# A change to a kernel

A Trainium2 kernel in Tile for eight cores. Each change is traced through the code before it is run; then its result is given, and at the end why.

## The reference

~~~python
import numpy as np
import jax
import jax.numpy as jnp
def _softmax(x, axis=-1):
    return jax.nn.softmax(x, axis=axis)
def _gelu(x):
    return jax.nn.gelu(x, approximate=True)
def _silu(x):
    return jax.nn.silu(x)
def _sigmoid(x):
    return jax.nn.sigmoid(x)
def _layernorm(x, axis=-1, eps=1e-05):
    m = jnp.mean(x, axis=axis, keepdims=True)
    v = jnp.var(x, axis=axis, keepdims=True)
    return (x - m) / jnp.sqrt(v + eps)
def _scatter_add(tgt, idx, src, axis=0):
    return tgt.at[idx].add(src)
def _segment_sum(src, seg, n):
    return jax.ops.segment_sum(src, seg, n)
kernel_name = 'mk_seq_postln_d1_jaxref_r8_2de4f1'
def setup_float32(seed: int=0):
    np.random.seed(seed)
    _w = jnp.asarray
    def _L0_attn_setup():
        import jax, jax.numpy as jnp
        import numpy as np
        B, S, D = (8, 512, 128)
        H, DK, DV, L = (8, 64, 64, 32)
        key = jax.random.key(0)
        ks = jax.random.split(key, 6)
        x = jax.random.normal(ks[0], (B, S, D), dtype=jnp.float32)
        sd = 1.0 / np.sqrt(D)
        Wq = jax.random.normal(ks[1], (D, H * DK), dtype=jnp.float32) * sd
        Wk = jax.random.normal(ks[2], (D, H * DK), dtype=jnp.float32) * sd
        Wv = jax.random.normal(ks[3], (D, H * DV), dtype=jnp.float32) * sd
        betas = jax.random.normal(ks[4], (1, H, 1, DV), dtype=jnp.float32)
        Wo = jax.random.normal(ks[5], (H * DV, D), dtype=jnp.float32) * (1.0 / np.sqrt(H * DV))
        return {'x': x, 'Wq': Wq, 'Wk': Wk, 'Wv': Wv, 'betas': betas, 'Wo': Wo}
    _L0_attn_in = _L0_attn_setup()
    def _L0_ffn_setup():
        import jax, jax.numpy as jnp
        import numpy as np
        B, S, H, F, E = (4, 256, 128, 512, 8)
        key = jax.random.key(0)
        ks = jax.random.split(key, 8)
        s = 1.0 / np.sqrt(H)
        sf = 1.0 / np.sqrt(F)
        return {'x': jax.random.normal(ks[0], (B, S, H), jnp.float32), 'wr': jax.random.uniform(ks[1], (H, E), jnp.float32, -s, s), 'br': jax.random.uniform(ks[2], (E,), jnp.float32, -s, s), 'w1': jax.random.uniform(ks[3], (E, H, F), jnp.float32, -s, s), 'b1': jax.random.uniform(ks[4], (E, F), jnp.float32, -s, s), 'w2': jax.random.uniform(ks[5], (E, F, H), jnp.float32, -sf, sf), 'b2': jax.random.uniform(ks[6], (E, H), jnp.float32, -sf, sf)}
    _L0_ffn_in = _L0_ffn_setup()
    _d = {'L0_attn_x': _L0_attn_in['x'], 'L0_attn_Wq': _L0_attn_in['Wq'], 'L0_attn_Wk': _L0_attn_in['Wk'], 'L0_attn_Wv': _L0_attn_in['Wv'], 'L0_attn_betas': _L0_attn_in['betas'], 'L0_attn_Wo': _L0_attn_in['Wo'], 'L0_ffn_wr': _L0_ffn_in['wr'], 'L0_ffn_br': _L0_ffn_in['br'], 'L0_ffn_w1': _L0_ffn_in['w1'], 'L0_ffn_b1': _L0_ffn_in['b1'], 'L0_ffn_w2': _L0_ffn_in['w2'], 'L0_ffn_b2': _L0_ffn_in['b2']}
    _x0 = _d['L0_attn_x']
    _d['L0_attn_x'] = jax.random.normal(jax.random.fold_in(jax.random.key(0), 1), (1, 2048, 128), dtype=_x0.dtype)
    del _x0
    return _d
def reference_float32(L0_attn_x, L0_attn_Wq, L0_attn_Wk, L0_attn_Wv, L0_attn_betas, L0_attn_Wo, L0_ffn_wr, L0_ffn_br, L0_ffn_w1, L0_ffn_b1, L0_ffn_w2, L0_ffn_b2):
    def _L0_attn_ref(x, Wq, Wk, Wv, betas, Wo):
        import jax, jax.numpy as jnp
        import numpy as np
        B, S, D = (8, 512, 128)
        H, DK, DV, L = (8, 64, 64, 32)
        b, s, d = x.shape
        n_seq = s // L
        xs = x.reshape(b, n_seq, L, d)
        def proj(W, dh):
            p = xs @ W
            return p.reshape(b, n_seq, L, H, dh).transpose(1, 0, 3, 2, 4)
        q = proj(Wq, DK)
        k = proj(Wk, DK)
        v = proj(Wv, DV)
        scale = 1.0 / np.sqrt(DK)
        gate = jax.nn.sigmoid(betas)
        mem0 = jnp.zeros((b, H, DK, DV), dtype=x.dtype)
        z0 = jnp.ones((b, H, DK, 1), dtype=x.dtype) / DK
        def step(carry, inp):
            mem, z = carry
            q_s, k_s, v_s = inp
            sq = jax.nn.elu(q_s) + 1.0
            att_mem = sq @ mem / (sq @ z)
            sk = jax.nn.elu(k_s) + 1.0
            mem = mem + jnp.einsum('bhlk,bhlv->bhkv', sk, v_s)
            z = z + sk.sum(axis=-2, keepdims=True).transpose(0, 1, 3, 2)
            att_dot = jax.nn.softmax(jnp.einsum('bhik,bhjk->bhij', q_s, k_s) * scale, axis=-1)
            att = att_dot @ v_s
            att = gate * att_mem + (1.0 - gate) * att
            return ((mem, z), att)
        _, outs = jax.lax.scan(step, (mem0, z0), (q, k, v))
        out = outs.transpose(1, 0, 3, 2, 4).reshape(b, s, H * DV)
        return out @ Wo
    def _L0_ffn_ref(x, wr, br, w1, b1, w2, b2):
        import jax, jax.numpy as jnp
        import numpy as np
        B, S, H, F, E = (4, 256, 128, 512, 8)
        scores = jnp.einsum('bsh,he->bse', x, wr) + br
        expert_id = jnp.argmax(scores, axis=-1)
        h = jnp.einsum('bsh,ehf->ebsf', x, w1) + b1[:, None, None, :]
        h = jax.nn.gelu(h, approximate=False)
        y = jnp.einsum('ebsf,efh->ebsh', h, w2) + b2[:, None, None, :]
        one_hot = jax.nn.one_hot(expert_id, E, dtype=x.dtype)
        out = jnp.einsum('ebsh,bse->bsh', y, one_hot)
        return out
    x = L0_attn_x
    x = _layernorm(x + _L0_attn_ref(x, L0_attn_Wq, L0_attn_Wk, L0_attn_Wv, L0_attn_betas, L0_attn_Wo), axis=-1)
    x = _layernorm(x + _L0_ffn_ref(x, L0_ffn_wr, L0_ffn_br, L0_ffn_w1, L0_ffn_b1, L0_ffn_w2, L0_ffn_b2), axis=-1)
    return x
_drawn_inputs = setup_float32
def setup_float32(seed=0):
    import zlib
    import numpy as np
    out = dict(_drawn_inputs(seed))
    spreads = {}
    factors = {'L0_ffn_b1': 3.144}
    for name, (base, spread) in spreads.items():
        noise = np.random.default_rng([zlib.crc32(name.encode()), seed]).standard_normal(out[name].shape)
        drawn = base * np.exp(spread * noise) if base else spread * noise
        out[name] = jnp.asarray(drawn.astype(out[name].dtype))
    for name, factor in factors.items():
        out[name] = (out[name] * factor).astype(out[name].dtype)
    return out
def setup_inputs():
    return {k: jnp.asarray(v).astype(jnp.bfloat16) for k, v in setup_float32(0).items()}
def reference(**inputs):
    out = reference_float32(**{k: v.astype(jnp.float32) for k, v in inputs.items()})
    return jax.tree.map(lambda v: v.astype(jnp.bfloat16), out)
~~~

## The kernel

This version passes the check below. Parts that the changes do not touch are left out, as marked.

~~~python
import numpy as np
import ml_dtypes
import concourse.bass as bass
from concourse import mybir
BF = mybir.dt.bfloat16
F32 = mybir.dt.float32
U32 = mybir.dt.uint32
AF = mybir.ActivationFunctionType
ALU = mybir.AluOpType
AX = mybir.AxisListType
def input_shard_spec():
    return {"L0_attn_x": (None, ("core_a", "core_b", "hbm"), None)}
CAP = 64
def _consts():
    p = np.arange(128)
    ident = np.eye(128, dtype=np.float32)
    cen = np.concatenate([ident - 1.0 / 128.0, np.zeros((128, 8), np.float32), np.full((128, 4), 1.0 / 128.0, np.float32)], axis=1)
    p4 = 4.0 ** np.arange(8)
# ... lines 19 to 25 stand in the diff
    z0[:, :, 64] = 1.0 / 64.0
    win = np.zeros((128, 15, 128), np.float32)
    win[:, 8:] = ident[:, None, :]
    bf = ml_dtypes.bfloat16
    misc = np.concatenate([cen, z0.reshape(128, 260), small, lower], axis=1)
    return misc.astype(bf), stab.astype(bf), blk.astype(bf), win.reshape(128, 1920).astype(bf)
def kernel(tc, ins, outs):
    nc = tc.nc
    x, out = ins["L0_attn_x"], outs[0]
    c_misc, c_k, c_blk, c_win = _consts()
    d_misc = nc.inline_tensor(c_misc, name="cst_misc")
    d_k = nc.inline_tensor(c_k, name="cst_k")
    d_blk = nc.inline_tensor(c_blk, name="cst_blk")
    d_win = nc.inline_tensor(c_win, name="cst_win")
    PE = nc.tensor
    V = nc.vector
    S = nc.scalar
    G = nc.gpsimd
    SY = nc.sync
    with tc.sbuf_pool(name="sb", bufs=1) as sb, tc.psum_pool(name="ps", bufs=1) as ps, tc.manual_schedule():
        PS = ps.tile([128, 4096], F32, offset=0, name="PS")
        def R(b, c0, n):
            return PS[:, b * 512 + c0:b * 512 + c0 + n]
        def RB(b, c0, n):
            return R(b, c0, n // 2).bitcast(BF)
        def R2(b, c0, n):
            return PS[:, b * 512:b * 512 + 1024].rearrange("p (r f) -> p r f", r=2)[:, :, c0:c0 + n]
        def T(shape, name, dt=BF):
            return sb.tile(shape, dt, name=name)
        def T2(shape, name, dt=BF):
            return [sb.tile(shape, dt, name=f"{name}{t}") for t in range(2)]
        xt = T([128, 2, 128], "xt")
        wq = T([128, 512], "wq")
        wk = T([128, 512], "wk")
        wv = T([128, 512], "wv")
        wo = T([128, 4, 128], "wo")
        bet = T([128, 4], "bet")
        wr = T([128, 8], "wr")
        brb = T([128, 8], "brb")
        w1 = T([128, 8, 512], "w1")
        w2 = T([128, 8, 512], "w2")
        b1p = T([128, 512], "b1p")
        b2p = T([128, 128], "b2p")
        idt = T([128, 128], "idt")
        misc = T([128, 560], "misc")
        stab = T([128, 512], "stab")
        blk = T([128, 512], "blk")
        dg = T([128, 8, 128], "dg")
        ident = idt[:]
        cen = misc[:, 0:128]
        cmat = misc[:, 0:136]
        z0 = misc[:, 140:400]
# ... lines 78 to 84 stand in the diff
        S.dma_start(out=wv[:], in_=ins["L0_attn_Wv"][:, :])
        SY.dma_start(out=wq[:], in_=ins["L0_attn_Wq"][:, :])
        SY.dma_start(out=bet[:], in_=ins["L0_attn_betas"][0, :, 0, :].rearrange("(c r) d -> (r d) c", r=2))
        SY.dma_start(out=wo[:], in_=ins["L0_attn_Wo"][:, :].rearrange("(c p) f -> p c f", p=128))
        SY.dma_start(out=wr[:], in_=ins["L0_ffn_wr"][:, :])
        SY.dma_start(out=misc[:], in_=d_misc[:, :])
        S.preload_act_table_set("natural_log_exp_and_others")
        inv = T([128, 128], "inv")
        zer = T([128, 260], "zer")
        vg = T2([128, 8, 65], "vg")
        V.memset(inv[:], 1.0 / 128.0)
        ones = T([128, 128], "ones")
        V.memset(ones[:], 1.0)
        V.memset(zer[:], 0.0)
        for t in range(2):
            V.memset(vg[t][:, :, 64:65], 1.0)
        G.memset(idt[:], 0.0)
        G.affine_select(out=idt[:], in_=idt[:], pattern=[[-1, 128]], compare_op=ALU.not_equal, fill=1.0, base=0, channel_multiplier=1)
        pid = G.partition_id()
        G.dma_start(out=dg[:].rearrange("p a b -> p (a b)"), in_=d_win[:, bass.ds(pid * 128, 1024)])
        G.memset(b1p[:], 0.0)
        G.memset(b2p[:], 0.0)
        G.memset(blk[:], 0.0)
        SY.dma_start(out=stab[:], in_=d_k[:, :])
        SY.dma_start(out=blk[0:8, :], in_=d_blk[:, :])
        SY.dma_start(out=brb[:], in_=ins["L0_ffn_br"][:].partition_broadcast(128))
        SY.dma_start(out=b1p[0:8, :], in_=ins["L0_ffn_b1"][:, :])
        SY.dma_start(out=b2p[0:8, :], in_=ins["L0_ffn_b2"][:, :])
        w1d = ins["L0_ffn_w1"][:, :, :].rearrange("e d f -> d e f")
        w2d = ins["L0_ffn_w2"][:, :, :].rearrange("e (p c) h -> p e (c h)", c=4)
        ones4 = ones[:].unsqueeze(1).to_broadcast([128, 4, 128])
# ... lines 116 to 118 left out
        def warm(b, c0, k):
            for _ in range(k):
                PE.matmul(R(b, c0, 252).rearrange("p (a f) -> p a f", a=2), inv[:], ones[:, 0:126].unsqueeze(1).to_broadcast([128, 2, 126]), start=False, stop=False, skip_group_check=True)
        def addone(b):
            PE.matmul(R(b, 0, 512).rearrange("p (a f) -> p a f", a=4), inv[:], ones4, start=True, stop=False, skip_group_check=True)
        TK = [slice(0, 128), slice(128, 256)]
        def f4(ap):
            return ap.rearrange("p (a f) -> p a f", a=4)
        fill(7, 2)
        addone(2)
        addone(3)
        for t in range(2):
            PE.transpose(RB(0, 64 * t, 128), xt[:, t, :], ident)
        xT = T([128, 256], "xT")
        V.tensor_copy(xT[:], RB(0, 0, 256))
        sk = T2([128, 512], "sk")
        ek = T2([128, 512], "ek")
        for t in range(2):
            PE.matmul(R(2 + t, 0, 512), xT[:, TK[t]], wk[:], start=False, stop=True, skip_group_check=True)
        for t in range(2):
            PE.matmul(R(4 + t, 0, 512), xT[:, TK[t]], wv[:], start=True, stop=True)
        def v3(t):
            return R(4 + t, 0, 512).rearrange("p (h d) -> p h d", h=8)
        for t in range(2):
            S.activation(ek[t][:], R(2 + t, 0, 512), AF.Exp, bias=-1.0)
            V.scalar_tensor_tensor(sk[t][:], ek[t][:], 1.0, R(2 + t, 0, 512), ALU.min, ALU.max)
        for t in range(2):
            S.activation(vg[t][:, :, 0:64], v3(t), AF.Copy)
        kT = T2([128, 4, 128], "kT")
        qT = T2([128, 4, 128], "qT")
        eq = T2([128, 4, 128], "eq")
        sqT = T2([128, 4, 128], "sqT")
        def proj_k(t):
# ... lines 152 to 171 stand in the diff
        copy_q(0)
        exp_q(0)
        gt2 = T([128, 2, 4], "gt2", F32)
        gate = gt2[:, 0]
        gat1 = gt2[:, 1]
        clo = T([128, 8], "clo")
        woT = T([128, 4, 128], "woT")
        wof = T([128, 4, 128], "wof", F32)
        wsm = T([128, 4, 9], "wsm", F32)
        woat = T([128, 2, 4, 136], "woat")
        wolt = T([128, 2, 4, 8], "wolt")
        grt = T([128, 2, 4, 8], "grt", F32)
        woa = [woat[:, 0], woat[:, 1]]
        wol = [wolt[:, 0], wolt[:, 1]]
        def gates():
            S.activation(gate, bet[:], AF.Exp, scale=-1.0)
        def gates2(i):
            if i == 0:
                V.tensor_scalar(gate, gate, 1.0, None, ALU.add)
            elif i == 1:
                V.reciprocal(gate, gate)
            else:
                V.tensor_scalar(gat1, gate, -1.0, 1.0, ALU.mult, ALU.add)
        def wo_tr():
            for c in range(4):
                PE.transpose(RB(7, 64 * c, 128), wo[:, c, :], ident)
        def wr_mm():
            PE.matmul(R(6, 260, 8), cen, wr[:], start=True, stop=True)
        def wr_hi():
            V.tensor_copy(misc[:, 128:136], R(6, 260, 8))
        def wr_lo():
            V.tensor_tensor(clo[:], R(6, 260, 8), misc[:, 128:136], ALU.subtract)
        def wo_copy():
            S.activation(woT[:], RB(7, 0, 512).rearrange("p (a f) -> p a f", a=4), AF.Copy)
        def wo_mul():
            for c in range(4):
                o = R(6, 272 + c * 16, 9)
                PE.matmul(o, woT[:, c, :], misc[:, 128:137], start=True, stop=False, skip_group_check=True)
                PE.matmul(o[:, 0:8], woT[:, c, :], clo[:], start=False, stop=True, skip_group_check=True)
        def wo_f():
            S.activation(wsm[:], R(6, 272, 64).rearrange("p (a f) -> p a f", a=4)[:, :, 0:9], AF.Copy)
        def wo_gate():
            G.tensor_tensor(wof[:], wo[:], wsm[:, :, 8:9].to_broadcast([128, 4, 128]), ALU.subtract)
            G.tensor_tensor(woa[1][:, :, 0:128], wof[:], gat1.unsqueeze(2).to_broadcast([128, 4, 128]), ALU.mult)
            for k in range(2):
                G.tensor_tensor(grt[:, k], wsm[:, :, 0:8], gt2[:, k].unsqueeze(2).to_broadcast([128, 4, 8]), ALU.mult)
            G.tensor_copy(woat[:, :, :, 128:136], grt[:])
            G.tensor_tensor(wolt[:], grt[:], woat[:, :, :, 128:136], ALU.subtract)
            G.tensor_tensor(woa[0][:, :, 0:128], wof[:], gate.unsqueeze(2).to_broadcast([128, 4, 128]), ALU.mult)
        def hs(h):
            return slice(64 * (h % 2), 64 * (h % 2) + 64)
        def tot():
            for h in range(8):
                f = 65 * (h // 2)
                for t in range(2):
                    PE.matmul(R(6, f, 65)[hs(h), :], sk[t][:, h * 64:h * 64 + 64], vg[t][:, h, :], start=(t == 0), stop=(t == 1))
        def tot0():
            for h in range(8):
                PE.matmul(R(7, 65 * (h // 2), 65)[hs(h), :], sk[0][:, h * 64:h * 64 + 64], vg[0][:, h, :], start=True, stop=True)
        tb = T2([128, 130], "tb")
        t0b = T([128, 4, 65], "t0b")
        every = T2([128, 8, 130], "every")
        fin = T2([128, 128], "fin")
        allo = T2([64, 8, 2, 128], "allo")
        def scores(t):
            for pr in range(4):
                for s in range(4):
                    for par in range(2):
                        r = slice(64 * par, 64 * par + 64)
# ... lines 241 to 247 stand in the diff
                    pr = h // 2
                    PE.matmul(R(sbk[t][pr // 2], 195 * (pr % 2) + 65 * (s - 1), 65)[hs(h), :], sk[t][0:32 * s, h * 64:h * 64 + 64], vg[t][0:32 * s, h, :], start=True, stop=True)
        def copy_states(t, half, e):
            o = stb[t][:, 2 * half:2 * half + 2].rearrange("p a s f -> p (a s f)")
            i = R(sbk[t][half], 0, 390)
            if e == "A":
                S.activation(o, i, AF.Copy)
            else:
                V.tensor_copy(o, i)
        mx = T2([128, 2, 4], "mx", F32)
        sd = T2([128, 2, 4, 32], "sd", F32)
        P = T2([128, 2, 4, 32], "P")
        Pn = T2([128, 2, 4, 32], "Pn")
        PT = T2([128, 2, 4, 32], "PT")
        sm = T2([128, 2, 4], "sm", F32)
        def sm_max(t):
            v = R2(4, 128 * t, 128).rearrange("p r (a k) -> p r a k", a=4)
            V.tensor_reduce(mx[t][:], v, AX.X, ALU.max)
        def sm_sub(t):
            v = R2(4, 128 * t, 128).rearrange("p r (a k) -> p r a k", a=4)
            V.tensor_tensor(sd[t][:], v, mx[t][:].unsqueeze(3).to_broadcast([128, 2, 4, 32]), ALU.subtract)
        def sm_exp(t):
            S.activation(P[t][:], sd[t][:], AF.Exp, scale=0.125)
        def sm_sum(t):
            V.tensor_reduce(sm[t][:], P[t][:], AX.X, ALU.add)
        def sm_rec(t):
            V.reciprocal(sm[t][:], sm[t][:])
        def sm_mul(t, e):
            e.tensor_tensor(Pn[t][:], P[t][:], sm[t][:].unsqueeze(3).to_broadcast([128, 2, 4, 32]), ALU.mult)
# ... lines 277 to 293 stand in the diff
            b0, b1 = nbk[t]
            v = PS[:].rearrange("p (b f) -> p b f", b=8)[:, b0:b1 + 1:b1 - b0, 0:260]
            return v.rearrange("p r (a k) -> p r a k", a=4)
        def mem_local(t):
            for par in range(2):
                r = slice(64 * par, 64 * par + 64)
                if t == 0:
                    PE.matmul(nv(t, par)[0:32, :], sqT[t][r, 0, 0:32], zer[r, :], start=True, stop=False, skip_group_check=True)
                else:
                    for pr in range(4):
                        PE.matmul(nv(t, par, 65 * pr, 65), sqT[t][r, pr, :], t0b[r, pr, :], start=(pr == 0), stop=False, skip_group_check=True)
            for pr in range(4):
                for s in (1, 2, 3):
                    for par in range(2):
                        r = slice(64 * par, 64 * par + 64)
                        q0 = slice(32 * s, 32 * s + 32)
                        PE.matmul(nv(t, par, 65 * pr, 65)[q0, :], sqT[t][r, pr, q0], stb[t][r, pr, s - 1, :], start=(t == 0 and pr == 0), stop=False, skip_group_check=True)
        mp = T2([128, 2, 65], "mp")
        mbk = (6, 7)
        def copy_mp(i):
            V.tensor_copy(mp[i][:].rearrange("p a f -> p (a f)"), R(mbk[i], 0, 130))
        def prior(i):
            o = R(mbk[i], 0, 130)
# ... lines 317 to 327 stand in the diff
        jk = T2([128, 128], "jk")
        var = T2([128, 1], "var", F32)
        rstd = T2([128, 1], "rstd", F32)
        lg = T2([128, 8], "lg", F32)
# ... lines 332 to 341 stand in the diff
        def att_rec(t):
            v = nv2(t)
            V.reciprocal(rm[t][:], v[:, :, :, 64])
        def att_mul(t):
# ... lines 346 to 352 stand in the diff
            PE.matmul(r[:, 128:136], xT[:, TK[t]], clo[:], start=False, stop=False, skip_group_check=True)
        def proj_w(t, k, last):
            for c in range(4):
# ... lines 356 to 370 stand in the diff
                V.tensor_copy(o, p)
        def n1_sq(t):
            S.activation(jk[t][:], rp(t)[:, 0:128], AF.Square, scale=float(128 ** -0.5), accum_out=var[t][:])
        def n1_rs(t):
            S.activation(var[t][:], var[t][:], AF.Ln, bias=1e-5)
            S.activation(rstd[t][:], var[t][:], AF.Exp, scale=-0.5)
        def n1_x(t):
            S.activation(x1[t][:], rp(t)[:, 0:128], AF.Copy, scale=rstd[t][:])
        def rd_lg(t):
            V.scalar_tensor_tensor(lg[t][:], rp(t)[:, 128:136], rstd[t][:, 0:1], brb[:], ALU.mult, ALU.add)
        def rd_max(t):
# ... lines 382 to 413 stand in the diff
        def copy_xm(i, e):
            o, p = xm[:, 4 * i:4 * i + 4, :].rearrange("p a f -> p (a f)"), R(4 + i, 0, 256)
            if e == "A":
                S.activation(o, p, AF.Copy)
            else:
                V.tensor_copy(o, p)
        def d_tr(t):
            for c in range(4):
                PE.transpose(RB(6, 256 * t + 64 * c, 128), D[t][:, 128 * c:128 * c + 128], ident)
        def copy_DT(t):
            V.tensor_copy(DT[t][:], f4(RB(6, 256 * t, 512)))
        w1v = w1[:].rearrange("p e (f c) -> p e c f", c=4)
        b1v = b1p[:].rearrange("p (f c) -> p c f", c=4)
        w2v = w2[:].rearrange("p e (c h) -> p e c h", c=4)
        g = T([128, 4, 512], "g")
        hbk = (2, 3, 1, 0)
        def up_b(fc):
            PE.matmul(R(hbk[fc], 0, 512), b1v[:, fc, :], blk[:], start=True, stop=False, skip_group_check=True)
        def up(fc):
            for e in range(8):
                PE.matmul(R(hbk[fc], 64 * e, 64), w1v[:, e, fc, :], xm[:, e, :], start=False, stop=(e == 7), skip_group_check=True)
        def gelu(fc):
            S.activation(g[:, fc, :], R(hbk[fc], 0, 512), AF.Gelu)
        def yv(pr):
            return R(4 + pr // 2, 128 * (pr % 2), 128)
        def down_b():
            for pr in range(4):
                PE.matmul(yv(pr), blk[:, 128 * pr:128 * pr + 128], b2p[:], start=(pr % 2 == 0), stop=False, skip_group_check=True)
        def down(fc):
            for e in range(8):
                PE.matmul(yv(e // 2)[hs(e), :], g[:, fc, 64 * e:64 * e + 64], w2v[:, e, fc, :], start=False, stop=(fc == 3), skip_group_check=True)
        ym = T([128, 4, 128], "ym")
        def copy_y(i, e):
            o, p = ym[:, 2 * i:2 * i + 2, :].rearrange("p a f -> p (a f)"), R(4 + i, 0, 256)
            if e == "A":
                S.activation(o, p, AF.Copy)
            else:
                V.tensor_copy(o, p)
        def rs(t):
            return R(7 if t == 0 else hbk[0], 0, 128)
        def res(t):
            PE.matmul(rs(t), ident, x1[t][:], start=True, stop=False, skip_group_check=True)
        def unsort(t, i):
            for c in (2 * i, 2 * i + 1):
                PE.matmul(rs(t), DT[t][:, c, :], ym[:, c, :], start=False, stop=(c == 3), skip_group_check=True)
# ... lines 459 to 491 stand in the diff
        r2 = T2([128, 1], "r2", F32)
        def n2_st(t):
            V.bn_stats(st6[t][:], rs(t))
            V.bn_aggr(mv[t][:], st6[t][:])
        def n2_rs(t):
            S.activation(lv[t][:], mv[t][:, 1:2], AF.Ln, bias=1e-5)
            S.activation(r2[t][:], lv[t][:], AF.Exp, scale=-0.5)
        def n2_out(t):
            V.tensor_scalar(fin[t][:], rs(t), mv[t][:, 0:1], r2[t][:, 0:1], ALU.subtract, ALU.mult)
        with tc.collective(replica_groups=[list(range(8))], shared_outs=[every[0][:], every[1][:], allo[0][:], allo[1][:]], sems=4) as cc:
            def gather(t):
                inc = cc.remote_dma_broadcast_einops(allo[t][:], fin[t][:], remote_sem=cc.sems[2 + t], repeat="R (p u) f -> S p R u f", sizes={"u": 2})
                cc.wait_inc(cc.sems[2 + t], inc, acquire=[allo[t][:]])
            def store(t):
                SY.dma_start(out=out[0].rearrange("(r t p u) f -> p t r (u f)", r=8, t=2, p=64)[:, t], in_=allo[t][:].rearrange("p r u f -> p r (u f)"))
            wo_tr()
            gates()
            tot()
            for i in range(2):
                tbi = V.tensor_copy(tb[i][:], R(6, 130 * i, 130))
                inc = cc.remote_dma_broadcast_einops(every[i][:], tb[i][:], remote_sem=cc.sems[i], repeat="R p f -> S p R f")
                cc.wait_inc(cc.sems[i], inc, acquire=[every[i][:]])
            for di in (SY.dma_start(out=w1[:, 0:4], in_=w1d[:, 0:4]),
                       SY.dma_start(out=w1[:, 4:8], in_=w1d[:, 4:8]),
                       SY.dma_start(out=w2[:, 0:4], in_=w2d[:, 0:4]),
# ... lines 517 to 612 stand in the diff
            up_b(1)
            rd_max(1)
            route(0)
# ... lines 616 to 626 stand in the diff
            route(1)
            copy_xm(0, "A")
            copy_xm(1, "V")
            d_tr(1)
            res(0)
            overflow()
            up(0)
            gelu(0)
            down_b()
# ... lines 636 to 659 stand in the diff
            n2_out(0)
            gather(0)
            n2_rs(1)
            n2_out(1)
            gather(1)
            store(0)
            store(1)
~~~

## The check

Each version is built for the chip and then run in the instruction-level simulator with its race detector on. The run must end, and the outputs must be finite and agree with the reference within bounds. A version can fail by a data race, a semaphore race, a deadlock, NaN or inf, wrong values, a read of memory that it has not written, or a refusal by the build. The simulator fills memory that was never written with NaN and refuses most reads of bytes that still belong to an earlier tile. Tile gives a tile its slot at its first write; tiles of one tag take their slots in the order in which the code first writes them, while other ready work may be reordered; a deadlock over slots is found when the kernel is built. The race detector takes semaphore waits and drains, with what follows from them, as order. Queue order serves between TensorE's matmuls and transposes, except in the row-tile case below; on another engine it does not order a compute instruction's write after an earlier compute instruction's read, whatever the distance. It also counts as data races, when nothing orders them, two engines on one PSUM bank and 32-partition quadrant, reads included; two matmuls from different row tiles of one tiling mode into one bank and quadrant; and two Pool instructions in which different Q7 cores both read or both write the same 16 partitions, the cores being counted from each operand's start partition. A wait on an engine's compute instruction covers its earlier compute instructions. Most reads of SBUF or PSUM bytes last written under another tensor's name are refused, padding included.

## Change 1, to the kernel above

~~~diff
--- before.py
+++ after.py
@@ -19,7 +19,7 @@
     slots = (128.0 + np.arange(64))[None, :] * p4[:, None]
     slots[:, CAP:] = -1.0
     stab = np.broadcast_to(slots.reshape(1, 512), (128, 512))
-    small = np.broadcast_to(np.concatenate([np.arange(8.0), p4, 128.0 * p4, CAP * p4])[None, :], (128, 32))
+    small = np.broadcast_to(np.concatenate([np.arange(8.0), p4, np.full(16, 128.0)])[None, :], (128, 32))
     lower = np.where(p[:, None] < p[None, :], 1.0, 0.0)
     blk = np.where(np.arange(8)[:, None] == np.arange(512)[None, :] // 64, 1.0, 0.0)
     z0 = np.zeros((128, 4, 65), np.float32)
@@ -78,7 +78,6 @@
         iota = misc[:, 400:408]
         p4 = misc[:, 408:416]
         base = misc[:, 416:424]
-        lim = misc[0:1, 424:432]
         lower = misc[:, 432:560]
         SY.dma_start(out=xt[:], in_=x[0].rearrange("(t p) f -> p t f", p=128))
         S.dma_start(out=wk[:], in_=ins["L0_attn_Wk"][:, :])
@@ -152,20 +151,20 @@
             for pr in range(4):
                 PE.matmul(R(1, pr * 128, 128), wk[:, pr * 128:pr * 128 + 128], xT[:, TK[t]], start=True, stop=True)
         def proj_q(t):
-            addone(0)
+            addone(t)
             for pr in range(4):
-                PE.matmul(R(0, pr * 128, 128), wq[:, pr * 128:pr * 128 + 128], xT[:, TK[t]], start=False, stop=(pr == 3), skip_group_check=True)
+                PE.matmul(R(t, pr * 128, 128), wq[:, pr * 128:pr * 128 + 128], xT[:, TK[t]], start=False, stop=(pr == 3), skip_group_check=True)
         def copy_k(t):
             if t == 0:
                 V.tensor_copy(kT[t][:], f4(R(1, 0, 512)))
             else:
                 S.activation(kT[t][:], f4(R(1, 0, 512)), AF.Copy)
         def copy_q(t):
-            S.activation(qT[t][:], f4(R(0, 0, 512)), AF.Copy, bias=-1.0)
+            S.activation(qT[t][:], f4(R(t, 0, 512)), AF.Copy, bias=-1.0)
         def exp_q(t):
-            S.activation(eq[t][:], f4(R(0, 0, 512)), AF.Exp, bias=-1.0)
+            S.activation(eq[t][:], f4(R(t, 0, 512)), AF.Exp, bias=-1.0)
         def sq(t):
-            V.scalar_tensor_tensor(sqT[t][:], eq[t][:], 1.0, f4(R(0, 0, 512)), ALU.min, ALU.max)
+            V.scalar_tensor_tensor(sqT[t][:], eq[t][:], 1.0, f4(R(t, 0, 512)), ALU.min, ALU.max)
         proj_k(0)
         proj_q(0)
         copy_k(0)
@@ -241,7 +240,7 @@
                         q0 = slice(32 * s, 32 * s + 32)
                         PE.matmul(R(4 + par, 128 * t + 32 * pr, 32)[q0, :], qT[t][r, pr, q0], kT[t][r, pr, q0], start=True, stop=True)
         stb = T2([128, 4, 3, 65], "stb")
-        sbk = ((2, 3), (1, 6))
+        sbk = ((2, 3), (0, 0))
         def states(t, half):
             for s in (3, 2, 1):
                 for h in range(4 * half, 4 * half + 4):
@@ -277,17 +276,21 @@
         def sm_tr(t):
             V.transpose(PT[t][:].rearrange("p r a k -> p (r a k)"), Pn[t][:].rearrange("p r a k -> p (r a k)"))
         asT = T2([128, 4, 4, 32], "asT")
-        abk = ((4, 5, 7, 1), (2, 3, 1, 0))
+        abk = ((2, 3, 4, 5), (2, 3, 4, 5))
         def seg_att(t):
             for h in range(8):
                 for s in range(4):
                     r = slice(32 * s, 32 * s + 32)
                     PE.matmul(R(abk[t][s], 32 * (h // 2), 32)[hs(h), :], vg[t][r, h, 0:64], PT[t][r, h % 2, h // 2, :], start=True, stop=True)
-        def copy_as(t, s0, n):
+        def copy_as(t, s0, n, e):
             b = abk[t][s0]
             i = PS[:, b * 512:(b + n) * 512].rearrange("p (s f) -> p s f", s=n)[:, :, 0:128]
-            S.activation(asT[t][:, :, s0:s0 + n].rearrange("p c s q -> p s c q"), i.rearrange("p s (c q) -> p s c q", c=4), AF.Copy)
-        nbk = ((2, 3), (4, 5))
+            o, i = asT[t][:, :, s0:s0 + n].rearrange("p c s q -> p s c q"), i.rearrange("p s (c q) -> p s c q", c=4)
+            if e == "A":
+                S.activation(o, i, AF.Copy)
+            else:
+                V.tensor_copy(o, i)
+        nbk = ((2, 3), (6, 7))
         def nv(t, par, c0=0, n=260):
             return R(nbk[t][par], c0, n)
         def nv2(t):
@@ -317,11 +320,11 @@
             PE.matmul(o, ident, z0[:, 0:130], start=True, stop=False)
             for r8 in range(8):
                 PE.matmul(o, dg[:, 7 - r8, :], every[i][:, r8, :], start=False, stop=(r8 == 7))
-        def mem_prior(t):
-            for pr in range(4):
+        def mem_prior(t, i):
+            for pr in (2 * i, 2 * i + 1):
                 for par in range(2):
                     r = slice(64 * par, 64 * par + 64)
-                    PE.matmul(nv(t, par, 65 * pr, 65), sqT[t][r, pr, :], mp[pr // 2][r, pr % 2, :], start=False, stop=(pr == 3), skip_group_check=True)
+                    PE.matmul(nv(t, par, 65 * pr, 65), sqT[t][r, pr, :], mp[i][r, pr % 2, :], start=False, stop=(pr == 3), skip_group_check=True)
         att = T2([128, 4, 2, 64], "att")
         rm = T2([128, 2, 4], "rm", F32)
         am = T2([128, 4, 128], "am")
@@ -332,10 +335,10 @@
         x1 = T2([128, 128], "x1")
         m8 = T2([128, 8], "m8", F32)
         i8 = T2([128, 8], "i8", U32)
-        fi = T2([128, 1], "fi", F32)
         D = T2([128, 512], "D")
         DT = T2([128, 4, 128], "DT")
-        ohs = T2([128, 8], "ohs")
+        oh = T2([128, 8], "oh")
+        ow = T2([128, 8], "ow")
         junk = T2([128, 8], "junk", F32)
         slot = T2([128, 1], "slot", F32)
         xm = T([128, 8, 64], "xm")
@@ -346,7 +349,7 @@
             v = nv2(t)
             V.tensor_tensor(att[t][:].rearrange("p a r d -> p r a d"), v[:, :, :, 0:64], rm[t][:].unsqueeze(3).to_broadcast([128, 2, 4, 64]), ALU.mult)
         def rp(t):
-            return R(7 if t == 0 else 6, 0, 136)
+            return R(1 if t == 0 else 6, 0, 136)
         def proj_x(t):
             r = rp(t)
             PE.matmul(r, xT[:, TK[t]], cmat, start=True, stop=False, skip_group_check=True)
@@ -356,15 +359,11 @@
                 a = asT[t][:, c].rearrange("p s q -> p (s q)") if k == 1 else am[t][:, c, :]
                 PE.matmul(rp(t), a, woa[k][:, c, :], start=False, stop=False, skip_group_check=True)
                 PE.matmul(rp(t)[:, 128:136], a, wol[k][:, c, :], start=False, stop=(last and c == 3), skip_group_check=True)
-        tbk = ((2, 2), (4, 5))
         def att_tr(t):
             for c in range(4):
-                PE.transpose(RB(tbk[t][c // 2], 64 * (c % 2 if t else c), 128), att[t][:, c].rearrange("p b d -> p (b d)"), ident)
-        def copy_am(t, i, e):
-            if t == 0:
-                o, p = am[t][:], RB(2, 0, 512).rearrange("p (a f) -> p a f", a=4)
-            else:
-                o, p = am[t][:, 2 * i:2 * i + 2], RB(tbk[t][i], 0, 256).rearrange("p (a f) -> p a f", a=2)
+                PE.transpose(RB(0, 256 * t + 64 * c, 128), att[t][:, c].rearrange("p b d -> p (b d)"), ident)
+        def copy_am(t, i, n, e):
+            o, p = am[t][:, i:i + n], RB(0, 256 * t + 64 * i, 128 * n).rearrange("p (a f) -> p a f", a=n)
             if e == "A":
                 S.activation(o, p, AF.Copy)
             else:
@@ -382,32 +381,28 @@
             V.max(m8[t][:], lg[t][:])
         def rd_idx(t):
             V.max_index(i8[t][:], m8[t][:], lg[t][:])
-        def rd_fi(t):
-            V.tensor_copy(fi[t][:], i8[t][:, 0:1])
-        def rd_ohs(t):
-            V.scalar_tensor_tensor(ohs[t][:], iota, fi[t][:, 0:1], p4, ALU.is_equal, ALU.mult)
+        def rd_oh(t):
+            V.tensor_tensor(oh[t][:], iota, i8[t][:, 0:1].to_broadcast([128, 8]), ALU.is_equal)
+        def rd_ow(t):
+            V.tensor_tensor(ow[t][:], oh[t][:], p4, ALU.mult)
         def rank(t):
             o = R(7, 256 + 8 * t, 8)
             PE.matmul(o, ident, base, start=True, stop=False, skip_group_check=True)
             if t == 1:
-                PE.matmul(o, ones[:], ohs[0][:], start=False, stop=False, skip_group_check=True)
-            PE.matmul(o, lower, ohs[t][:], start=False, stop=True, skip_group_check=True)
+                PE.matmul(o, ones[:], oh[0][:], start=False, stop=False, skip_group_check=True)
+            PE.matmul(o, lower, oh[t][:], start=False, stop=True, skip_group_check=True)
         def rd_slot(t):
-            V.scalar_tensor_tensor(junk[t][:], iota, fi[t][:, 0:1], R(7, 256 + 8 * t, 8), ALU.is_equal, ALU.mult, accum_out=slot[t][:])
+            V.scalar_tensor_tensor(junk[t][:], ow[t][:], 1.0, R(7, 256 + 8 * t, 8), ALU.mult, ALU.mult, accum_out=slot[t][:])
         def rd_D(t, sl):
             V.tensor_scalar(D[t][:], stab[:], sl[t][:, 0:1], None, ALU.is_equal)
         def count():
             for t in range(2):
-                PE.matmul(R(7, 272, 8), ones[:], ohs[t][:], start=(t == 0), stop=(t == 1), skip_group_check=True)
-        over = T([1, 8], "over", F32)
-        nover = T([1, 1], "nover", F32)
+                PE.matmul(R(7, 272, 8), ones[:], oh[t][:], start=(t == 0), stop=(t == 1), skip_group_check=True)
         flag = T([1, 1], "flag", mybir.dt.int32)
         def overflow():
-            V.tensor_tensor(over[:], R(7, 272, 8)[0:1, :], lim, ALU.is_gt)
-            V.tensor_reduce(nover[:], over[:], AX.X, ALU.add)
-            V.tensor_copy(flag[:], nover[:])
+            V.tensor_reduce(flag[:], R(7, 272, 8)[0:1, :], AX.X, ALU.max)
         def load_flag():
-            return nc.values_load(flag[:], engines=(mybir.EngineType.PE, mybir.EngineType.DVE, mybir.EngineType.Activation), min_val=0, max_val=8)
+            return nc.values_load(flag[:], engines=(mybir.EngineType.PE, mybir.EngineType.DVE, mybir.EngineType.Activation), min_val=0, max_val=256)
         def route(t):
             for i in range(2):
                 PE.matmul(R(4 + i, 0, 256), x1[t][:], D[t][:, 256 * i:256 * i + 256], start=(t == 0), stop=(t == 1), skip_group_check=True)
@@ -459,33 +454,43 @@
         pw = T2([128, 1], "pw", F32)
         slk = T2([128, 1], "slk", F32)
         okk = T2([128, 1], "okk", F32)
+        xmk = T([128, 8, 64], "xmk")
+        Dk = T2([128, 512], "Dk")
+        DTk = T2([128, 4, 128], "DTk")
+        gk = T([128, 512], "gk")
+        ymk = T([128, 4, 128], "ymk")
         def extra(k):
             for t in range(2):
-                V.scalar_tensor_tensor(junk[t][:], iota, fi[t][:, 0:1], p4, ALU.is_equal, ALU.mult, accum_out=pw[t][:])
+                V.scalar_tensor_tensor(junk[t][:], oh[t][:], 1.0, p4, ALU.mult, ALU.mult, accum_out=pw[t][:])
                 V.scalar_tensor_tensor(slk[t][:], pw[t][:], float(-CAP * k), slot[t][:], ALU.mult, ALU.add)
                 V.scalar_tensor_tensor(okk[t][:], pw[t][:], 128.0, slk[t][:], ALU.mult, ALU.is_le)
                 V.tensor_tensor(slk[t][:], slk[t][:], okk[t][:], ALU.mult)
-                rd_D(t, slk)
-                route(t)
-            copy_xm(0, "A")
-            copy_xm(1, "V")
+                V.tensor_scalar(Dk[t][:], stab[:], slk[t][:, 0:1], None, ALU.is_equal)
+                PE.matmul(R(3, 0, 512), x1[t][:], Dk[t][:], start=(t == 0), stop=(t == 1), skip_group_check=True)
+                for c in range(4):
+                    PE.transpose(RB(6, 256 * t + 64 * c, 128), Dk[t][:, 128 * c:128 * c + 128], ident)
+            S.activation(xmk[:].rearrange("p a f -> p (a f)"), R(3, 0, 512), AF.Copy)
             for t in range(2):
-                d_tr(t)
-            for t in range(2):
-                copy_DT(t)
-            down_b()
+                V.tensor_copy(DTk[t][:], f4(RB(6, 256 * t, 512)))
+            for pr in range(4):
+                PE.matmul(R(3, 128 * pr, 128), blk[:, 128 * pr:128 * pr + 128], b2p[:], start=(pr == 0), stop=False, skip_group_check=True)
             for fc in range(4):
-                b = (3, 1, 0, 6)[fc]
+                b = fc % 2
                 PE.matmul(R(b, 0, 512), b1v[:, fc, :], blk[:], start=True, stop=False, skip_group_check=True)
                 for e in range(8):
-                    PE.matmul(R(b, 64 * e, 64), w1v[:, e, fc, :], xm[:, e, :], start=False, stop=(e == 7), skip_group_check=True)
-                S.activation(g[:, fc, :], R(b, 0, 512), AF.Gelu)
-                down(fc)
-            copy_y(0, "A")
-            copy_y(1, "V")
+                    PE.matmul(R(b, 64 * e, 64), w1v[:, e, fc, :], xmk[:, e, :], start=False, stop=(e == 7), skip_group_check=True)
+                S.activation(gk[:], R(b, 0, 512), AF.Gelu)
+                for e in range(8):
+                    PE.matmul(R(3, 128 * (e // 2), 128)[hs(e), :], gk[:, 64 * e:64 * e + 64], w2v[:, e, fc, :], start=False, stop=(fc == 3), skip_group_check=True)
+            V.tensor_copy(ymk[:].rearrange("p a f -> p (a f)"), R(3, 0, 512))
             for t in range(2):
-                for i in range(2):
-                    unsort(t, i)
+                for c in range(4):
+                    PE.matmul(rs(t), DTk[t][:, c, :], ymk[:, c, :], start=False, stop=False, skip_group_check=True)
+        def extras(flagv, k=1):
+            if k < 256 // CAP:
+                with tc.If(flagv > CAP * k, preferred_fallthrough_block=False):
+                    extra(k)
+                    extras(flagv, k + 1)
         st6 = T2([128, 6], "st6", F32)
         mv = T2([128, 2], "mv", F32)
         lv = T2([128, 1], "lv", F32)
@@ -517,96 +522,90 @@
                        SY.dma_start(out=w2[:, 4:8], in_=w2d[:, 4:8])):
                 tc.add_manual_dep(di.ins, tbi.ins.name, mybir.DependencyInfo(mybir.DependencyClass.Sync, mybir.DependencyReason.DATA), reason="after exchange")
             proj_k(1)
+            wr_mm()
             scores(0)
+            wr_hi()
             sm_max(0)
-            wr_mm()
+            wr_lo()
+            wo_copy()
+            copy_k(1)
             states(0, 0)
-            wr_hi()
-            states(0, 1)
-            wo_copy()
             sm_sub(0)
-            tot0()
-            copy_k(1)
-            wr_lo()
+            wo_mul()
             gates2(0)
             sm_exp(0)
+            states(0, 1)
             sq(0)
-            wo_mul()
+            wo_f()
             copy_states(0, 0, "A")
             proj_q(1)
             copy_states(0, 1, "A")
             gates2(1)
             sm_sum(0)
-            wo_f()
             gates2(2)
             wo_gate()
-            S.activation(t0b[:], f4(R(7, 0, 260)), AF.Copy)
+            tot0()
             sm_rec(0)
-            copy_q(1)
             prior(0)
-            sm_mul(0, V)
             exp_q(1)
-            mem_local(0)
-            sm_tr(0)
             prior(1)
             copy_mp(0)
+            copy_q(1)
+            sm_mul(0, V)
+            mem_local(0)
+            copy_mp(1)
+            sm_tr(0)
+            S.activation(t0b[:], f4(R(7, 0, 260)), AF.Copy)
+            mem_prior(0, 0)
+            mem_prior(0, 1)
+            states(1, 0)
+            copy_states(1, 0, "A")
+            sq(1)
             scores(1)
-            copy_mp(1)
             sm_max(1)
-            states(1, 0)
-            mem_prior(0)
+            states(1, 1)
+            att_rec(0)
             sm_sub(1)
-            att_rec(0)
-            copy_states(1, 0, "A")
+            copy_states(1, 1, "A")
+            mem_local(1)
+            mem_prior(1, 0)
+            mem_prior(1, 1)
             sm_exp(1)
-            states(1, 1)
             att_mul(0)
-            seg_att(0)
-            copy_states(1, 1, "A")
-            copy_as(0, 0, 2)
-            copy_as(0, 2, 1)
-            copy_as(0, 3, 1)
-            sq(1)
-            warm(3, 260, 3)
-            att_tr(0)
-            warm(3, 260, 1)
-            copy_am(0, 0, "A")
             sm_sum(1)
             sm_rec(1)
+            sm_mul(1, G)
+            att_rec(1)
+            seg_att(0)
+            att_tr(0)
+            copy_as(0, 0, 4, "A")
+            copy_am(0, 0, 4, "A")
+            att_mul(1)
             proj_x(0)
             proj_w(0, 1, False)
-            sm_mul(1, G)
-            mem_local(1)
-            mem_prior(1)
-            att_rec(1)
             proj_w(0, 0, True)
-            att_mul(1)
-            n1_sq(0)
             sm_tr(1)
-            warm(4, 260, 1)
             att_tr(1)
             seg_att(1)
+            n1_sq(0)
+            copy_am(1, 0, 4, "A")
+            proj_x(1)
+            copy_as(1, 0, 2, "A")
+            copy_as(1, 2, 2, "V")
+            proj_w(1, 0, False)
+            proj_w(1, 1, True)
             n1_rs(0)
             rd_lg(0)
+            rd_max(0)
             n1_x(0)
-            rd_max(0)
-            copy_am(1, 0, "A")
-            copy_am(1, 1, "A")
-            copy_as(1, 0, 2)
             rd_idx(0)
-            copy_as(1, 2, 1)
-            copy_as(1, 3, 1)
-            proj_x(1)
-            warm(6, 140, 2)
-            rd_fi(0)
-            proj_w(1, 0, False)
-            rd_ohs(0)
+            rd_oh(0)
             rank(0)
+            rd_ow(0)
             rd_slot(0)
-            proj_w(1, 1, True)
-            rd_D(0, slot)
             n1_sq(1)
             n1_rs(1)
+            rd_D(0, slot)
             rd_lg(1)
             n1_x(1)
             up_b(0)
@@ -616,11 +615,11 @@
             up_b(2)
             up_b(3)
             rd_idx(1)
-            rd_fi(1)
-            rd_ohs(1)
+            rd_oh(1)
             S.preload_act_table_set("gelu_and_others")
             d_tr(0)
             rank(1)
+            rd_ow(1)
             rd_slot(1)
             rd_D(1, slot)
             count()
@@ -636,24 +635,21 @@
             for fc in range(1, 4):
                 up(fc)
                 gelu(fc)
-            S.preload_act_table_set("natural_log_exp_and_others")
             copy_DT(0)
             copy_DT(1)
             flagv = load_flag()
             res(1)
-            for fc in range(4):
+            for fc in range(3):
                 down(fc)
+            extras(flagv)
+            down(3)
             copy_y(0, "A")
+            S.preload_act_table_set("natural_log_exp_and_others")
             copy_y(1, "V")
             unsort(0, 0)
             unsort(1, 0)
             unsort(0, 1)
             unsort(1, 1)
-            with tc.If(flagv > 0):
-                S.preload_act_table_set("gelu_and_others")
-                for k in range(1, 256 // CAP):
-                    extra(k)
-                S.preload_act_table_set("natural_log_exp_and_others")
             n2_st(0)
             n2_st(1)
             n2_rs(0)
~~~

### Trace

1. The hunks in order:
- Constants: `small` becomes expert ids, `p4`, and sixteen 128.0; `lim` goes.
- `proj_q`, `copy_q`, `exp_q`, `sq`: bank 0 becomes bank `t`.
- `sbk[1]` goes from (1, 6) to (0, 0).
- `abk` becomes banks 2 to 5 for both tiles; `copy_as` gets an engine argument; `nbk[1]` becomes (6, 7).
- `mem_prior` is split by pair half; `rp(0)` moves to bank 1; attention transposes go to bank 0, columns 256*t of 512 bf16 each.
- Routing: `oh`, `ow` replace `fi`, `ohs`; `flag` is a max over counts.
- `extra` gets its own buffers and uses banks 3, 6, 0, 1; `extras` nests the Ifs.
- The main sequence is reordered; `tot0`, the `t0b` copy and the `prior` calls change places.

2. Does routing arithmetic still hold? `base` is now 128 and `lower`@`oh` counts earlier tokens of each expert, so the rank is 128+n. `ow` is one-hot times `p4`, and `rd_slot` sums `ow`*rank = (128+n)*4^e. `stab` holds (128+j)*4^e for j below 64. These match. For t=1 the `ones`@`oh[0]` term adds tile 0's count. `rd_oh` compares bf16 `iota` with uint32 `i8`; the Trainium skill says VectorE converts stream elements to fp32, and ids 0 to 7 are exact. `oh` and `ow` are written before `rank` and `rd_slot` in the sequence.

3. Does the overflow path match? `count` accumulates `oh[0]` and `oh[1]`, giving plain counts; the maximum is at most 256, which is `max_val`. `extras` runs k=1,2,3 under `flagv > 64*k`, i.e. only when some expert exceeds the slots so far. In `extra`, `Dk`, `xmk`, `DTk`, `gk`, `ymk` are all written before read. Bank 3 was `hbk[1]`, read by `gelu(1)` already; banks 0 and 1 were `hbk[3]` and `hbk[2]`, also read. `down(3)` into banks 4 and 5 is untouched by it. The additions go into `rs(t)`, banks 7 and 2, opened by `res`; `unsort` closes later. The Gelu table is still active there, as the next preload comes after `extras`.

4. Banks 0 and 1 early on. `proj_k(1)` fills bank 1, `copy_k(1)` reads it, then `proj_q(1)` writes it with `addone(1)`. `exp_q(1)`, `copy_q(1)`, `sq(1)` read it, all ahead of `proj_x(0)` into the same bank. Bank 0: `sq(0)` reads query 0 ahead of `states(1, 0)`; `copy_states(1, 0, "A")` comes before `states(1, 1)` rewrites the same 390 columns. `copy_states(1, 1)` precedes `att_tr(0)`. The lifetimes are in order.

5. Banks 2 to 5. `copy_states(0, ...)` reads banks 2 and 3 before `mem_local(0)` starts there. `att_mul(0)` reads them before `seg_att(0)`. The scores in 4 and 5 are last read by `sm_sub(1)`, which precedes `seg_att(0)`. In `seg_att`, each row tile s has its own bank 2+s, so no two row tiles share a bank. The copies of `asT[0]` precede `seg_att(1)`. This closes.

6. Bank 6: `tot` in columns 0 to 259 was copied to `tb`; `wr_mm` uses 260 to 267 and `wo_mul` 272 to 335. `wr_hi`, `wr_lo` and `wo_f` are all issued before `prior(0)`, whose start clears only bits and overwrites columns 0 to 129. `copy_mp(0)` then reads them before `mem_local(1)`. Row tiles par 0 and par 1 go to banks 6 and 7 separately.

7. Bank 7 is the remaining one. `wo_tr` results are taken by `wo_copy`, then `tot0()` writes `R(7, 65 * (h // 2), 65)`: heads 0,1 in columns 0 to 64, heads 2,3 in 65 to 129, heads 4,5 in 130 to 194, heads 6,7 in 195 to 259. Next in the new order come `prior(0)`, `exp_q(1)` and `prior(1)`. With `mbk = (6, 7)`, `prior(1)` has `o = R(7, 0, 130)` and opens with `PE.matmul(o, ident, z0[:, 0:130], start=True, stop=False)`.

8. Is the total in columns 0 to 129 read before that write? Its only reader is `S.activation(t0b[:], f4(R(7, 0, 260)), AF.Copy)`. In the old sequence this stood right after `wo_gate()`, before both `prior` calls. The new sequence is `tot0()`, `sm_rec(0)`, `prior(0)`, `exp_q(1)`, `prior(1)`, `copy_mp(0)`, `copy_q(1)`, `sm_mul`, `mem_local(0)`, `copy_mp(1)`, `sm_tr(0)`, then the `t0b` copy. So the read comes after the overwrite, and the dependence follows program order: the copy waits for `prior(1)`, not the reverse. By the Trainium skill's PSUM page a `first_mm` matmul overwrites its output, so columns 0 to 129 hold the prior state only; columns 130 to 259, unwritten by it, keep their data.

9. What follows? `t0b[:, 0]` and `t0b[:, 1]` hold the cross-core prior of pairs 2 and 3 (heads 4 to 7), in place of tile 0's sum for heads 0 to 3. `mem_local(1)` multiplies `sqT[1][r, pr]` by `t0b[r, pr]` for every pair, so heads 0 to 3 of tile 1 get a foreign memory and normaliser on every core. On core 0 the prior is only `z0`, so heads 0 to 3 lose the 128 tokens of tile 0 altogether; on core 7 about 1792 tokens of the wrong heads are mixed in. All values are finite, and the normaliser stays positive, so no NaN arises. There is no race, since Tile orders the pair as written.

10. Is the error visible? Half the heads of half the tokens have a wrong `att_mem`, weighted by a gate near one half. The perturbation enters the first layer norm and the router scores, so near-tied tokens can also change expert, which moves a whole row. The exact bounds are not printed, so small tolerance room remains.

11. Forecast: steps 2 to 6 close. The certain fault is in steps 7 to 9: `prior(1)` destroys half of `tot0` before `t0b` is copied, on every schedule. The run should end finite with wrong outputs.

Verdict before the run: it gives wrong values (chance of passing: 5 in 100).

### Result

The version gave wrong values.

~~~text
AssertionError: relative error 2.220441e-02 > 2e-2
assert 0.022204414532682227 < 0.02
~~~

## Trying a fix

Steps 7 to 9 found it: `prior(1)` overwrites half of `tot0` in bank 7 before `t0b` is copied. The resulting memories for heads 0 to 3 give the relative error 2.220441e-02, over the bound 2e-2. The copy can go back ahead of `prior(1)`.

~~~diff
--- before.py
+++ after.py
@@ -546,4 +546,5 @@
             wo_gate()
             tot0()
+            S.activation(t0b[:], f4(R(7, 0, 260)), AF.Copy)
             sm_rec(0)
             prior(0)
@@ -556,5 +557,4 @@
             copy_mp(1)
             sm_tr(0)
-            S.activation(t0b[:], f4(R(7, 0, 260)), AF.Copy)
             mem_prior(0, 0)
             mem_prior(0, 1)
~~~

The copy now follows `tot0()` directly, so `prior(1)` waits for it and all 260 columns reach `t0b`. It needs no later result, so no cycle of waits arises, and `t0b` has no earlier reader. The remaining risk is a second numerical fault, because 2.22e-2 is only slightly over the bound and the error without this fault is unknown. The other bank lifetimes recount cleanly. Chance of passing: 90 in 100.

The patched version passed the check.

The run confirms that putting the `t0b` copy ahead of `prior(1)` removes the wrong values in the simulator; the patched version was not run on a chip. The patch cures the fault and keeps the rest of the change. It gives up letting `prior(1)` write before Scalar has read bank 7. Any place for the copy between `tot0()` and `prior(1)` would keep the same data. The run does not show whether the overflow arms were taken.

## Why change 1 failed

The rule comes from the code's order and from the Trainium skill's page "PSUM — Partial Sum Buffer": a `start=True` matmul overwrites the elements that it writes, while Tile keeps the written order of a write and a later read. Before the change the `t0b` copy stood ahead of both `prior` calls, which protected these columns. A chip would compute from the same overwritten sums, since the page gives the overwrite as hardware behaviour.

The trace in hindsight. Steps 7 to 9 decided it: bank 7's columns, the moved copy, and what `mem_local(1)` then multiplies.

Step 6 is loose on one number: `wo_mul` writes nine columns of each sixteen from 272, so its last column is 328, while 335 is the end of the slice that `wo_f` views. No lifetime depends on it. Step 4's "the same 390 columns" holds, as 2 × 195 = 390. Step 9's "about 1792 tokens" recounts as 7 × 256 = 1792.

The result settles step 10's doubt about tolerance: the error exceeds the bound by about 11 percent, so the margin was narrow. The patched version, which keeps every other line of the change, bears out steps 2 to 6 for the check's inputs, apart from overflow arms that those inputs may not reach.

To carry over. When a reorder moves the copy out of a PSUM bank, list every write to that bank between the producer and the copy's new place, and compare columns: a later `start=True` matmul overwrites the columns that it writes, one without `start=True` adds to them or overwrites them, and Tile keeps the written order without objecting.
